# A change to a kernel

A Trainium2 kernel in Tile for eight cores. Each change is traced through the code before it is run; then its result is given, and at the end why.

## The inputs

From the reference program:

~~~python
kernel_name = 'mk_decoder_postln_d1_seqx_r8_69216d'
~~~

The reference program's inputs, by name, type and shape, before any split over the cores:

~~~text
x: bfloat16 [2, 256, 256]
ctx_2048: bfloat16 [2, 512, 256]
L0_attn_W_q: bfloat16 [256, 256]
L0_attn_W_kv: bfloat16 [256, 256]
L0_attn_W_o: bfloat16 [256, 256]
L0_xattn_wq: bfloat16 [256, 2048]
L0_xattn_wk: bfloat16 [256, 512]
L0_xattn_wv: bfloat16 [256, 512]
L0_xattn_wo: bfloat16 [2048, 256]
L0_xattn_wk_ctx: bfloat16 [256, 512]
L0_xattn_wv_ctx: bfloat16 [256, 512]
L0_xattn_q_norm_w: bfloat16 [128]
L0_xattn_k_norm_w: bfloat16 [128]
L0_ffn_w_gate: bfloat16 [1024, 256]
L0_ffn_w_up: bfloat16 [1024, 256]
L0_ffn_w_down: bfloat16 [256, 1024]
~~~

## The kernel

This version passes the check below. Lines that stand in the diff are not repeated here, as marked.

~~~python
import numpy as np
import ml_dtypes
from concourse import mybir
import concourse.bass as bass
BF = mybir.dt.bfloat16
F32 = mybir.dt.float32
U16 = mybir.dt.uint16
I32 = mybir.dt.int32
AF = mybir.ActivationFunctionType
ALU = mybir.AluOpType
AX = mybir.AxisListType
GROUPS = [list(range(8))]
NEG = -1.0e30
SAFE = 60.0
def input_shard_spec():
    g = ("core_a", "core_b")
    r = ("core_a", "core_b", "hbm")
    return {
        "x": ("hbm", None, None),
        "ctx_2048": ("hbm", None, None),
        "L0_xattn_wq": (None, g),
        "L0_xattn_wk": (None, g),
        "L0_xattn_wv": (None, g),
        "L0_xattn_wk_ctx": (None, g),
        "L0_xattn_wv_ctx": (None, g),
        "L0_xattn_wo": (g, None),
        "L0_ffn_w_gate": (r, None),
        "L0_ffn_w_up": (r, None),
        "L0_ffn_w_down": (None, r),
    }
def _tables():
    n = np.arange(16)
    ang = 2 * np.pi * np.outer(np.arange(8), n) / 16
    cos, sin, alt = np.cos(ang), np.sin(ang), (-1.0) ** n
    ua = np.sqrt(2) / 4 * cos
    ua[0] = 0.25
    ub = -np.sqrt(2) / 4 * sin
    ub[0] = alt / 4
    g1 = cos / 16
    g2 = -cos / 16
    g2[0] = alt / 16
    g3 = -sin / 16
    ft = np.zeros((128, 192))
    gd = np.zeros((2, 128, 128))
    bo = np.zeros((128, 128))
    for h in range(8):
        c = slice(16 * h, 16 * h + 16)
        fa = slice(8 * h, 8 * h + 8)
        fb = slice(64 + 8 * h, 72 + 8 * h)
        ft[c, fa] = ua.T
        ft[c, fb] = ub.T
        ft[c, 128 + 8 * h:136 + 8 * h] = ua.T
        gd[0, fa, c], gd[0, fb, c] = g1, g2
        gd[1, fa, c], gd[1, fb, c] = g3, g3
        for u in (fa, fb):
            for w in (fa, fb):
                bo[u, w] = 1
    ident = np.eye(128)
    ones = np.ones((128, 128))
    tri = np.triu(ones)
    c1 = np.concatenate([ident, ft], 1)
    cen = np.eye(256) - 1.0 / 256
    cen = cen.reshape(2, 128, 256).transpose(1, 0, 2).reshape(128, 512)
    c1b = np.concatenate([tri, ones, bo, gd[0].T, gd[1].T], 1)
    inv = 1.0 / 10000.0 ** (np.arange(0, 128, 2) / 128)
    fr = np.outer(inv, np.arange(256))
    cs = np.concatenate([np.cos(fr)] * 2, 0)
    sn = np.concatenate([np.sin(fr), -np.sin(fr)], 0)
# ... lines 69 to 110 stand in the diff
    d1, d1b, dc, d2 = (nc.inline_tensor(t, name=f"tab{i}") for i, t in enumerate(_tables()))
    V, S, G, T = nc.vector, nc.scalar, nc.gpsimd, nc.tensor
    ET = mybir.EngineType
    ORDERED = {ET.PE, ET.Activation, ET.DVE}
    I = ins
    with tc.sbuf_pool(name="sb", bufs=1) as sb, tc.sbuf_pool(name="rot", bufs=3) as rot, \
            tc.psum_pool(name="pa", bufs=4) as pa, tc.psum_pool(name="pc", bufs=2) as pcl, tc.psum_pool(name="psc", bufs=2) as psc:
        def st(shape, dt, name):
            return sb.tile(shape, dt, name=name)
        def A(shape, dt, name):
            return pa.tile(shape, dt, name=name, tag="a")
        def C(shape, dt, name):
            return pcl.tile(shape, dt, name=name, tag="c")
        def Q(shape, dt, name):
            return psc.tile(shape, dt, name=name, tag="s")
        def load(eng, shape, src, name):
            t = st(shape, BF, name)
            eng.dma_start(out=t[:], in_=src)
            return t
        kp = lambda ap: ap.rearrange("(k p) d -> p k d", p=128)
        S.preload_act_table_set("natural_log_exp_and_others")
        x_nat = load(nc.sync, [128, 2, 256], kp(I["x"][0]), "x_nat")
        c1 = load(nc.scalar, [128, 320], d1[:, :], "c1")
        wq0 = load(nc.sync, [128, 2, 256], kp(I["L0_attn_W_q"][:, :]), "wq0")
        wkv0 = load(nc.scalar, [128, 2, 256], kp(I["L0_attn_W_kv"][:, :]), "wkv0")
        c1b = load(nc.sync, [128, 640], d1b[:, :], "c1b")
        ctx = load(nc.gpsimd, [128, 4, 256], kp(I["ctx_2048"][0]), "ctx")
        wo0 = load(nc.sync, [128, 2, 256], kp(I["L0_attn_W_o"][:, :]), "wo0")
        cen = load(nc.sync, [128, 512], dc[:, :], "cen")
        wkvc = st([128, 2, 256], BF, "wkvc")
        nc.sync.dma_start(out=wkvc[:, :, 0:128], in_=kp(I["L0_xattn_wk_ctx"][:, :]))
        nc.sync.dma_start(out=wkvc[:, :, 128:256], in_=kp(I["L0_xattn_wv_ctx"][:, :]))
# ... lines 143 to 149 stand in the diff
        nc.sync.dma_start(out=wkv[:, :, 128:256], in_=kp(I["L0_xattn_wv"][:, :]))
        wffn = st([128, 768], BF, "wffn")
        nc.sync.dma_start(out=wffn[:, 0:256], in_=I["L0_ffn_w_gate"][:, :])
        nc.sync.dma_start(out=wffn[:, 256:512], in_=I["L0_ffn_w_up"][:, :])
        nc.sync.dma_start(out=wffn[:, 512:768].rearrange("p (k c) -> p k c", k=2), in_=kp(I["L0_ffn_w_down"][:, :]))
        wo = load(nc.gpsimd, [128, 4, 256], kp(I["L0_xattn_wo"][:, :]), "wo")
        ident = c1[:, 0:128]
        ft = c1[:, 128:320]
        tri = c1b[:, 0:128]
        ones = c1b[:, 128:256]
        bones = c1b[:, 256:384]
        gm = (c1b[:, 384:512], c1b[:, 512:640])
        cenv = cen[:].rearrange("p (k c) -> p k c", k=2)
        cosT = c2[:, 0:256]
        sinT = c2[:, 256:512]
        maskT = c2[:, 512:640]
# ... lines 166 to 171 stand in the diff
        V.memset(eps6[:], 1e-6)
        va = st([128, 6, 129], BF, "va")
        V.memset(va[:, :, 128:129], 1.0)
        def rsqrt(dst, src, tag, bias=None, scale=1.0, mid=F32):
            l = rot.tile(list(dst.shape), mid, name=f"ln{tag}")
            if bias is None:
                S.activation(out=l[:], in_=src, func=AF.Ln, scale=scale)
            else:
                S.activation(out=l[:], in_=src, func=AF.Ln, bias=bias[0:dst.shape[0], :], scale=scale)
            return S.activation(out=dst, in_=l[:], func=AF.Exp, scale=-0.5)
        tok = lambda t: slice(t * 128, (t + 1) * 128)
        front = tc.manual_schedule(engines=ORDERED)
        front.__enter__()
        xT_p = A([128, 2, 256], BF, "xT_p")
        for k in range(2):
            for t in range(2):
                T.transpose(xT_p[:, k, tok(t)], x_nat[:, t, k * 128:(k + 1) * 128], ident)
        xT = st([128, 2, 256], BF, "xT")
        V.tensor_copy(out=xT[:], in_=xT_p[:])
        wpq = st([128, 2, 256], BF, "wpq")
        wq_p = A([128, 2, 256], F32, "wpq_p")
        for m in range(2):
            for k in range(2):
                T.matmul(wq_p[:, m, k * 128:(k + 1) * 128], lhsT=wq0[:, k, m * 128:(m + 1) * 128], rhs=ft[:, 0:128], start=True, stop=True)
        S.copy(out=wpq[:], in_=wq_p[:])
        wpk = st([128, 2, 384], BF, "wpk")
        for m in range(2):
            w_p = A([128, 384], F32, "wpk_p")
            for k in range(2):
                T.matmul(w_p[:, k * 192:(k + 1) * 192], lhsT=wkv0[:, k, m * 128:(m + 1) * 128], rhs=ft, start=True, stop=True)
            V.tensor_copy(out=wpk[:, m, :], in_=w_p[:])
        kvh = st([128, 2, 2, 192], BF, "kvh")
        ssk = st([128, 2, 2, 8], F32, "ssk")
        rsk1 = st([128, 2, 2, 8], F32, "rsk1")
        rsT = st([128, 2, 256], BF, "rsT")
# ... lines 207 to 233 stand in the diff
                                in1=rsk1[:, t, k].unsqueeze(1).unsqueeze(3).broadcast_to([128, 3, 8, 8]), op=ALU.mult)
            V.tensor_tensor(out=q1T[:, t], in0=q1_p[t][:], in1=rsT[:, t].rearrange("p (o t) -> p o t", o=2), op=ALU.mult)
        def s1_scan(t):
            kc = Q([128, 2, 2, 128], F32, "kc_p")
            for j in range(2):
                for k in range(2):
                    c = slice(j * 64, j * 64 + 128)
                    if t == 0:
                        T.matmul(kc[:, j, k, :], lhsT=kvh[:, 0, k, c], rhs=tri, start=True, stop=True)
# ... lines 243 to 249 stand in the diff
        def s1_res(t):
            p = A([128, 2, 128], F32, "xc_p")
            xc_p[t] = p
            for o in range(2):
                for k in range(2):
                    T.matmul(p[:, o, :], lhsT=cenv[:, k, o * 128:(o + 1) * 128], rhs=xT[:, k, tok(t)], start=(o == 0 and k == 0), stop=False)
        def s1_out(t):
            p = xc_p[t]
            for o in range(2):
# ... lines 259 to 264 stand in the diff
            for o in range(2):
# ... lines 266 to 296 stand in the diff
            wc = C([128, 2], F32, "wc_p")
            for j in range(2):
                T.matmul(wc[:, j:j + 1], lhsT=nw[0:1, j, :], rhs=ident[0:1, 0:1], start=True, stop=True)
            V.tensor_copy(out=wcol[:, 0:2], in_=wc[:])
# ... lines 301 to 324 stand in the diff
            V.tensor_reduce(out=wm[:], in_=nw[:], axis=AX.X, op=ALU.max, apply_absolute_value=True)
            bound = st([1, 1], F32, "bound")
            V.tensor_tensor(out=bound[:], in0=wm[:, 0:1], in1=wm[:, 1:2], op=ALU.mult)
            V.tensor_scalar(out=flag[:], in0=bound[:], scalar1=float(128.0 ** 0.5), scalar2=SAFE, op0=ALU.mult, op1=ALU.is_gt)
# ... lines 329 to 379 stand in the diff
            sT = Q([128, 4, 128], F32, "sT")
            diag = c == 4 + t
# ... lines 382 to 388 stand in the diff
            for h in range(4):
                T.matmul(ob[t][h // 2][:, h % 2, :], lhsT=pT[t][:, c, h, :], rhs=va[:, c, :], start=(c == 0 and h % 2 == 0), stop=(c == 4 + t and h % 2 == 1))
        def finish(t):
            on = rot.tile([128, 4, 128], BF, name="on")
            op = C([128, 4, 128], BF, "oT_p")
            rl = rot.tile([128, 2, 2], F32, name="rl")
            for g in (1, 0):
                V.reciprocal(out=rl[:, g, :], in_=ob[t][g][:, :, 128])
            V.tensor_tensor(out=on[:, 0:2, :], in0=ob[t][0][:, :, 0:128], in1=rl[:, 0, :].unsqueeze(2).broadcast_to([128, 2, 128]), op=ALU.mult)
            for h in (2, 3):
                S.activation(out=on[:, h, :], in_=ob[t][1][:, h - 2, 0:128], func=AF.Copy, scale=rl[:, 1, h - 2:h - 1])
            for h in range(4):
                T.transpose(op[:, h, :], on[:, h, :], ident)
            V.tensor_copy(out=oT[:, :, tok(t)], in_=op[:])
        send = st([128, 8, 2, 32], BF, "send")
        pp = {}
        def wo_res(t):
            pp[t] = C([128, 2, 128], F32, "wo_p")
            for o in range(2):
                T.matmul(pp[t][:, o, :], lhsT=qident, rhs=x1T[:, o, tok(t)], start=o == 0, stop=False)
        def wo_out(t):
            for o in range(2):
# ... lines 411 to 418 stand in the diff
                    V.tensor_copy(out=dst, in_=src)
        wfq = st([128, 768], BF, "wfq")
        wsend = st([128, 768], BF, "wsend")
        wall = st([128, 8, 768], BF, "wall")
        def share_weights():
# ... lines 424 to 430 stand in the diff
            V.tensor_scalar(out=wsend[:, 512:768], in0=wt[:, 512:768], scalar1=wd[:], scalar2=None, op0=ALU.add)
# ... lines 432 to 491 stand in the diff
            cc.remote_dma_broadcast_einops(wall[:], wsend[:], remote_sem=recv, repeat="R p f -> S p R f")
            cc.wait_inc(recv, 16, acquire=[wall[:]])
        _, (unsafe,) = nc.values_load_multi_w_load_instructions(
            flag[:], engines=[ET.PE, ET.Activation, ET.DVE, ET.Pool, ET.SP],
# ... lines 496 to 506 stand in the diff
            for t in range(2):
                nk = 5 + t
                for h in range(4):
                    sc0 = Q([128, 512], F32, "sc0")
                    sc1 = Q([128, 256], F32, "sc1")
                    q = qT[:, t, h, :]
                    T.matmul(sc0[:], lhsT=q, rhs=kn[:, 0:512], start=True, stop=True)
                    n1 = (nk - 4) * 128
                    T.matmul(sc1[:, 0:n1], lhsT=q, rhs=kn[:, 512:nk * 128], start=True, stop=False)
                    T.matmul(sc1[:, n1 - 128:n1], lhsT=ident, rhs=mask, start=False, stop=True)
                    m2 = rot.tile([128, 2], F32, name="m2")
                    V.tensor_reduce(out=m2[:, 0:1], in_=sc0[:], axis=AX.X, op=ALU.max)
                    V.tensor_reduce(out=m2[:, 1:2], in_=sc1[:, 0:n1], axis=AX.X, op=ALU.max)
                    nm = rot.tile([128, 1], F32, name="nm")
                    V.tensor_reduce(out=nm[:], in_=m2[:], axis=AX.X, op=ALU.max, negate=True)
                    pr = rot.tile([128, 768], BF, name="pr")
                    l2 = rot.tile([128, 2], F32, name="l2")
                    S.activation(out=pr[:, 0:512], in_=sc0[:], func=AF.Exp, bias=nm[:], accum_out=l2[:, 0:1])
                    S.activation(out=pr[:, 512:512 + n1], in_=sc1[:, 0:n1], func=AF.Exp, bias=nm[:], accum_out=l2[:, 1:2])
                    ll = rot.tile([128, 1], F32, name="ll")
                    V.tensor_reduce(out=ll[:], in_=l2[:], axis=AX.X, op=ALU.add)
                    rl = rot.tile([128, 1], F32, name="rl2")
                    V.reciprocal(out=rl[:], in_=ll[:])
                    V.tensor_scalar(out=pr[:, 0:nk * 128], in0=pr[:, 0:nk * 128], scalar1=rl[:], scalar2=None, op0=ALU.mult)
                    ptp = C([128, 768], BF, "pT_p")
                    for c in range(nk):
                        T.transpose(ptp[:, c * 128:(c + 1) * 128], pr[:, c * 128:(c + 1) * 128], ident)
                    p2 = rot.tile([128, 768], BF, name="p2")
                    V.tensor_copy(out=p2[:, 0:nk * 128], in_=ptp[:, 0:nk * 128])
                    op = A([128, 128], F32, "o2_p")
                    for c in range(nk):
                        T.matmul(op[:], lhsT=va[:, c, 0:128], rhs=p2[:, c * 128:(c + 1) * 128], start=c == 0, stop=c == nk - 1)
                    S.copy(out=oT[:, h, tok(t)], in_=op[:])
            for t in range(2):
                wo_res(t)
                wo_out(t)
        got = st([128, 2, 8, 32], BF, "got")
        with tc.collective(replica_groups=GROUPS, shared_outs=[got[:]], sems=1) as cc:
            (recv,) = cc.sems
            cc.remote_dma_broadcast_einops(got[:], send[:], remote_sem=recv, rearrange="R p S o j -> S p o R j")
# ... lines 547 to 608 stand in the diff
~~~

## The check

Each version is built for the chip and then run in the instruction-level simulator with its race detector on. The run must end, and the outputs must be finite and agree with the reference within bounds. A version can fail by a data race, a semaphore race, a deadlock, NaN or inf, wrong values, a read of memory that it has not written, or a refusal by the build. The simulator fills memory that was never written with NaN and refuses most reads of bytes that still belong to an earlier tile. Tile gives a tile its slot at its first write; tiles of one tag take their slots in the order in which the code first writes them, while other ready work may be reordered; a deadlock over slots is found when the kernel is built.

## Change 1, to the kernel above

~~~diff
--- before.py
+++ after.py
@@ -69,42 +69,46 @@
     i = np.arange(128)
     maskT = np.where(i[:, None] > i[None, :], NEG, 0.0)
     perm = np.roll(ident, 64, axis=0)
-    c2 = np.concatenate([cs, sn, maskT, maskT.T, 0.25 * ident, perm], 1)
+    blk = np.zeros((128, 128))
+    for q in range(128):
+        blk[(q % 4) * 32 + q // 4, q] = 1
+    c2 = np.concatenate([cs, sn, maskT, maskT.T, 0.25 * ident, perm, blk], 1)
     bf = ml_dtypes.bfloat16
     return c1.astype(bf), c1b.astype(bf), cen.astype(bf), c2.astype(bf)
-def _quant(nc, pool, parts, mfrac, maxn, bcast_eng, tag):
+def _quant(nc, pool, x, o, nr, mfrac, maxn, tag, spread, eng=None, am=None):
     v = nc.vector
+    eng = eng or v
     kk = 1.5 * 2.0 ** 7 * 2.0 ** -mfrac
     lim = maxn / 4
-    st = []
-    for n, (x, o) in enumerate(parts):
-        P, w = x.shape
-        nb = w // 32
-        mk = lambda s, nm: pool.tile(s, BF, name=f"{nm}{tag}{n}")
-        st.append(dict(x=x.rearrange("p (b c) -> p b c", c=32), o=o.rearrange("p (b c) -> p b c", c=32),
-                       am=mk([P, nb], "am"), pw=mk([P, nb], "pw"), iv=mk([P, nb], "iv"),
-                       xn=mk([P, nb, 32], "xn"), ex=mk([P, nb, 32], "ex"), t=mk([P, nb, 32], "tq"),
-                       bc=lambda z, P=P, nb=nb: z[:].unsqueeze(2).broadcast_to([P, nb, 32])))
-    for s in st:
-        v.tensor_reduce(out=s["am"][:], in_=s["x"], axis=AX.X, op=ALU.max, apply_absolute_value=True)
-    for s in st:
-        v.tensor_scalar(out=s["pw"][:].bitcast(U16), in0=s["am"][:].bitcast(U16), scalar1=0x7F80, scalar2=None, op0=ALU.bitwise_and)
-    for s in st:
-        v.tensor_scalar(out=s["iv"][:].bitcast(U16), in0=s["pw"][:].bitcast(U16), scalar1=-1.0, scalar2=float(0x7F00), op0=ALU.mult, op1=ALU.add)
-    for s in st:
-        bcast_eng.tensor_tensor(out=s["xn"][:], in0=s["x"], in1=s["bc"](s["iv"]), op=ALU.mult)
-    for s in st:
-        v.tensor_scalar(out=s["xn"][:], in0=s["xn"][:], scalar1=lim, scalar2=-lim, op0=ALU.min, op1=ALU.max)
-    for s in st:
-        v.tensor_scalar(out=s["ex"][:].bitcast(U16), in0=s["xn"][:].bitcast(U16), scalar1=0x7F80, scalar2=None, op0=ALU.bitwise_and)
-    for s in st:
-        v.tensor_scalar(out=s["ex"][:], in0=s["ex"][:], scalar1=0.25, scalar2=kk, op0=ALU.max, op1=ALU.mult)
-    for s in st:
-        v.tensor_tensor(out=s["t"][:], in0=s["xn"][:], in1=s["ex"][:], op=ALU.add)
-    for s in st:
-        v.tensor_tensor(out=s["t"][:], in0=s["t"][:], in1=s["ex"][:], op=ALU.subtract)
-    for s in st:
-        bcast_eng.tensor_tensor(out=s["o"], in0=s["t"][:], in1=s["bc"](s["pw"]), op=ALU.mult)
+    P, w = x.shape
+    mk = lambda s, nm: pool.tile(s, BF, name=f"{nm}{tag}")
+    cb = lambda z: z.rearrange("p (r c b) -> p r c b", r=nr, b=4)
+    bc = lambda z: z.rearrange("p (r b c) -> p r b c", r=nr, b=4)
+    blocks = lambda z: cb(z).rearrange("p r c b -> p r b c") if spread else bc(z)
+    if am is None:
+        am = mk([P, nr, 4], "am")
+        first = lambda: v.tensor_reduce(out=am[:], in_=blocks(x), axis=AX.X, op=ALU.max, apply_absolute_value=True)
+    else:
+        first = None
+    pw, iv, xn, ex, t = mk([P, nr, 4], "pw"), mk([P, nr, 4], "iv"), mk([P, w], "xn"), mk([P, w], "ex"), mk([P, w], "tq")
+    def scaled(dst, src, z, dst_spread):
+        if spread:
+            return eng.tensor_tensor(out=cb(dst), in0=cb(src), in1=z[:].unsqueeze(2).broadcast_to([P, nr, 32, 4]), op=ALU.mult)
+        d = cb(dst).rearrange("p r c b -> p r b c") if dst_spread else bc(dst)
+        return eng.tensor_tensor(out=d, in0=bc(src), in1=z[:].unsqueeze(3).broadcast_to([P, nr, 4, 32]), op=ALU.mult)
+    u = lambda z: z[:].bitcast(U16)
+    return dict(
+        am=first,
+        pw=lambda: v.tensor_scalar(out=u(pw), in0=u(am), scalar1=0x7F80, scalar2=None, op0=ALU.bitwise_and),
+        iv=lambda: v.tensor_scalar(out=u(iv), in0=u(pw), scalar1=-1.0, scalar2=float(0x7F00), op0=ALU.mult, op1=ALU.add),
+        xn=lambda: scaled(xn[:], x, iv, False),
+        cl=lambda: v.tensor_scalar(out=xn[:], in0=xn[:], scalar1=lim, scalar2=-lim, op0=ALU.min, op1=ALU.max),
+        mk=lambda: v.tensor_scalar(out=u(ex), in0=u(xn), scalar1=0x7F80, scalar2=None, op0=ALU.bitwise_and),
+        mx=lambda: v.tensor_scalar(out=ex[:], in0=ex[:], scalar1=0.25, scalar2=kk, op0=ALU.max, op1=ALU.mult),
+        ad=lambda: v.tensor_tensor(out=t[:], in0=xn[:], in1=ex[:], op=ALU.add),
+        sb=lambda: v.tensor_tensor(out=t[:], in0=t[:], in1=ex[:], op=ALU.subtract),
+        ou=lambda: scaled(o, t[:], pw, True),
+    )
 def kernel(tc, ins, outs):
     nc = tc.nc
     out = outs[0]
@@ -143,7 +147,7 @@
         nw = st([1, 2, 128], BF, "nw")
         nc.sync.dma_start(out=nw[:, 0, :], in_=I["L0_xattn_q_norm_w"][:].partition_broadcast(1))
         nc.sync.dma_start(out=nw[:, 1, :], in_=I["L0_xattn_k_norm_w"][:].partition_broadcast(1))
-        c2 = load(nc.sync, [128, 1024], d2[:, :], "c2")
+        c2 = load(nc.sync, [128, 1152], d2[:, :], "c2")
         wq = load(nc.gpsimd, [128, 2, 512], kp(I["L0_xattn_wq"][:, :]), "wq")
         wkv = st([128, 2, 256], BF, "wkv")
         nc.sync.dma_start(out=wkv[:, :, 0:128], in_=kp(I["L0_xattn_wk"][:, :]))
@@ -166,6 +170,7 @@
         mask = c2[:, 640:768]
         qident = c2[:, 768:896]
         perm = c2[:, 896:1024]
+        blk = c2[:, 1024:1152]
         eps5 = st([128, 1], F32, "eps5")
         V.memset(eps5[:], 1e-5)
         eps6 = st([128, 1], F32, "eps6")
@@ -207,27 +212,33 @@
         q1T = st([128, 2, 2, 128], BF, "q1T")
         prod = st([128, 2, 2, 2, 128], BF, "prod")
         q1_p, kv_p, ssT_p = [], [], []
-        def s1_proj(t):
+        def s1_q(t):
             p = A([128, 2, 128], F32, "q1_p")
             q1_p.append(p)
             for o in range(2):
                 for k in range(2):
                     T.matmul(p[:, o, :], lhsT=wpq[:, k, o * 128:(o + 1) * 128], rhs=xT[:, k, tok(t)], start=k == 0, stop=k == 1)
+        def s1_kv(t):
             p = A([128, 2, 192], F32, "kv1_p")
             kv_p.append(p)
             for k in range(2):
                 T.matmul(p[:], lhsT=xT[:, k, tok(t)], rhs=wpk[:, k, :], start=k == 0, stop=k == 1)
+        def s1_sq(t):
             sqT = rot.tile([128, 256], BF, name="sqT")
             S.activation(out=sqT[:], in_=q1_p[t][:].rearrange("p o t -> p (o t)"), func=AF.Square)
             sq = rot.tile([128, 2, 128], F32, name="sq")
-            S.activation(out=sq[:], in_=p[:, :, 0:128], func=AF.Square)
+            S.activation(out=sq[:], in_=kv_p[t][:, :, 0:128], func=AF.Square)
+            s1_sqs[t] = sq
             ss = Q([128, 256], F32, "ssT_p")
             ssT_p.append(ss)
             T.matmul(ss[:], lhsT=bones, rhs=sqT[:], start=True, stop=True)
-            V.tensor_reduce(out=ssk[:, t], in_=sq[:].rearrange("p k (a h c) -> p k h a c", a=2, h=8), axis=AX.XY, op=ALU.add)
-        def s1_norm(t):
+        s1_sqs = {}
+        def s1_red(t):
+            V.tensor_reduce(out=ssk[:, t], in_=s1_sqs[t][:].rearrange("p k (a h c) -> p k h a c", a=2, h=8), axis=AX.XY, op=ALU.add)
+        def s1_rs(t):
             rsqrt(rsk1[:, t], ssk[:, t], "s1")
             rsqrt(rsT[:, t], ssT_p[t][:], "qT")
+        def s1_norm(t):
             for k in range(2):
                 V.tensor_tensor(out=kvh[:, t, k].rearrange("p (a h c) -> p a h c", a=3, h=8),
                                 in0=kv_p[t][:, k].rearrange("p (a h c) -> p a h c", a=3, h=8),
@@ -243,7 +254,10 @@
                     else:
                         T.matmul(kc[:, j, k, :], lhsT=kvh[:, 0, k, c], rhs=ones, start=True, stop=False)
                         T.matmul(kc[:, j, k, :], lhsT=kvh[:, 1, k, c], rhs=tri, start=False, stop=True)
-            V.tensor_tensor(out=prod[:, t], in0=kc[:], in1=q1T[:, t].unsqueeze(1).broadcast_to([128, 2, 2, 128]), op=ALU.mult)
+            kcs[t] = kc
+        kcs = {}
+        def s1_prod(t):
+            V.tensor_tensor(out=prod[:, t], in0=kcs[t][:], in1=q1T[:, t].unsqueeze(1).broadcast_to([128, 2, 2, 128]), op=ALU.mult)
         x1T = st([128, 2, 256], BF, "x1T")
         mm = st([128, 2, 2, 256], BF, "mm")
         xc_p = {}
@@ -259,6 +273,8 @@
                 for j in range(2):
                     for k in range(2):
                         T.matmul(p[:, o, :], lhsT=mm[:, j, k, o * 128:(o + 1) * 128], rhs=prod[:, t, j, k, :], start=False, stop=(o == 1 and j == 1 and k == 1))
+        def s1_var(t):
+            p = xc_p[t]
             sq = rot.tile([128, 2, 128], BF, name="sqx")
             S.activation(out=sq[:], in_=p[:], func=AF.Square)
             v = Q([128, 128], F32, "var_p")
@@ -266,31 +282,36 @@
                 T.matmul(v[:], lhsT=ones, rhs=sq[:, o, :], start=o == 0, stop=o == 1)
             rstd = rot.tile([128, 128], F32, name="rstd1")
             rsqrt(rstd[:], v[:], "x1", bias=eps5, scale=1.0 / 256)
+            rstd1[t] = rstd
+        rstd1 = {}
+        def s1_apply(t):
+            p, rstd = xc_p[t], rstd1[t]
             V.tensor_tensor(out=x1T[:, :, tok(t)], in0=p[:], in1=rstd[:].unsqueeze(1).broadcast_to([128, 2, 128]), op=ALU.mult)
-        def mix():
+        woT = st([128, 2, 256], BF, "woT")
+        def mix1():
             woT_p = C([128, 2, 256], F32, "woT_p")
             for k in range(2):
                 for o in range(2):
                     T.matmul(woT_p[:, k, :], lhsT=wo0[:, o, k * 128:(k + 1) * 128], rhs=cenv[:, o, :], start=o == 0, stop=o == 1)
-            woT = st([128, 2, 256], BF, "woT")
-            S.copy(out=woT[:], in_=woT_p[:])
+            V.tensor_copy(out=woT[:], in_=woT_p[:])
+        def mix2():
             for j in range(2):
                 m_p = C([128, 2, 256], F32, "mm_p")
                 for k in range(2):
                     T.matmul(m_p[:, k, :], lhsT=gm[j], rhs=woT[:, k, :], start=True, stop=True)
-                if j:
-                    V.tensor_copy(out=mm[:, j], in_=m_p[:])
-                else:
-                    S.copy(out=mm[:, j], in_=m_p[:])
+                S.copy(out=mm[:, j], in_=m_p[:])
         kT = st([128, 768], BF, "kT")
-        rsk = st([128, 6], F32, "rsk")
+        rsk = st([128, 2], F32, "rsk")
         cT = st([128, 2, 512], BF, "cT")
         def ctx_T():
             for k in range(2):
                 cp = C([128, 512], BF, "cT_p")
                 for t in range(4):
                     T.transpose(cp[:, tok(t)], ctx[:, t, k * 128:(k + 1) * 128], ident)
-                V.tensor_copy(out=cT[:, k, :], in_=cp[:])
+                cps[k] = cp
+        cps = {}
+        def ctx_Tc(k):
+            V.tensor_copy(out=cT[:, k, :], in_=cps[k][:])
         wcol = st([128, 3], F32, "wcol")
         tabs = st([128, 4, 256], BF, "tabs")
         def norm_tables():
@@ -301,24 +322,32 @@
             V.tensor_scalar(out=wcol[:, 2:3], in0=wc[:, 0:1], scalar1=float(128.0 ** -0.5), scalar2=None, op0=ALU.mult)
         def rope_tables():
             for j, w in enumerate((2, 1)):
-                V.tensor_scalar(out=tabs[:, 2 * j], in0=cosT, scalar1=wcol[:, w:w + 1], scalar2=None, op0=ALU.mult)
-                V.tensor_scalar(out=tabs[:, 2 * j + 1], in0=sinT, scalar1=wcol[:, w:w + 1], scalar2=None, op0=ALU.mult)
-        def ctx_kv():
+                G.tensor_scalar(out=tabs[:, 2 * j], in0=cosT, scalar1=wcol[:, w:w + 1], scalar2=1.0, op0=ALU.mult, op1=ALU.mult)
+                G.tensor_scalar(out=tabs[:, 2 * j + 1], in0=sinT, scalar1=wcol[:, w:w + 1], scalar2=1.0, op0=ALU.mult, op1=ALU.mult)
+        cx = {}
+        def ctx_k():
             p = C([128, 512], F32, "ck_p")
             for k in range(2):
                 T.matmul(p[:], lhsT=wkvc[:, k, 0:128], rhs=cT[:, k, :], start=k == 0, stop=k == 1)
             sq = st([128, 512], BF, "sqc")
             S.activation(out=sq[:], in_=p[:], func=AF.Square)
-            S.activation(out=kT[:, 0:512], in_=p[:], func=AF.Copy, scale=wcol[:, 1:2])
+            ps = Q([128, 512], F32, "cs_p")
+            T.matmul(ps[:], lhsT=ones, rhs=sq[:], start=True, stop=True)
+            cx.update(p=p, ps=ps)
+        def ctx_ln():
+            cx["ln"] = st([128, 512], F32, "lnc")
+            S.activation(out=cx["ln"][:], in_=cx["ps"][:], func=AF.Ln, bias=eps6[:], scale=1.0 / 128)
+        def ctx_exp():
+            cx["rs"] = st([128, 512], BF, "rsc")
+            S.activation(out=cx["rs"][:], in_=cx["ln"][:], func=AF.Exp, scale=-0.5)
+        def ctx_kT():
+            V.scalar_tensor_tensor(out=kT[:, 0:512], in0=cx["p"][:], scalar=wcol[:, 1:2], in1=cx["rs"][:], op0=ALU.mult, op1=ALU.mult)
+        def ctx_v():
             pv = C([128, 4, 128], F32, "cv_p")
             for t in range(4):
                 for k in range(2):
                     T.matmul(pv[:, t, :], lhsT=cT[:, k, tok(t)], rhs=wkvc[:, k, 128:256], start=k == 0, stop=k == 1)
             V.tensor_copy(out=va[:, 0:4, 0:128], in_=pv[:])
-            ps = C([128, 4], F32, "cs_p")
-            for t in range(4):
-                T.matmul(ps[:, t:t + 1], lhsT=sq[:, tok(t)], rhs=ones[:, 0:1], start=True, stop=True)
-            rsqrt(rsk[:, 0:4], ps[:], "c", bias=eps6, scale=1.0 / 128)
         flag = st([1, 1], I32, "flag")
         def bound_flag():
             wm = st([1, 2], F32, "wm")
@@ -329,51 +358,59 @@
         qT = st([128, 2, 4, 128], BF, "qT")
         oT = st([128, 4, 256], BF, "oT")
         qp, kvp, sqs, rsq, tabq = {}, {}, {}, {}, {}
-        def proj(t):
+        bc4 = lambda z: z.unsqueeze(1).broadcast_to([128, 4, 128])
+        def proj_q(t):
             p = A([128, 4, 128], F32, "q_p")
             qp[t] = p
             for h in range(4):
                 for k in range(2):
                     T.matmul(p[:, h, :], lhsT=wq[:, k, h * 128:(h + 1) * 128], rhs=x1T[:, k, tok(t)], start=k == 0, stop=k == 1)
+        def proj_kv(t):
             r = A([128, 4, 128], F32, "kv_p")
             kvp[t] = r
             for k in range(2):
                 T.matmul(r[:, 0, :], lhsT=wkv[:, k, 0:128], rhs=x1T[:, k, tok(t)], start=k == 0, stop=k == 1)
             for k in range(2):
                 T.matmul(r[:, 1, :], lhsT=x1T[:, k, tok(t)], rhs=wkv[:, k, 128:256], start=k == 0, stop=k == 1)
+        def proj_sq(t):
             sq = rot.tile([128, 4, 128], BF, name="sqq")
-            S.activation(out=sq[:], in_=p[:], func=AF.Square)
+            S.activation(out=sq[:], in_=qp[t][:], func=AF.Square)
             sk = rot.tile([128, 128], BF, name="sqk")
-            S.activation(out=sk[:], in_=r[:, 0, :], func=AF.Square)
+            S.activation(out=sk[:], in_=kvp[t][:, 0, :], func=AF.Square)
             sqs[t] = (sq, sk)
+        def proj_ssq(t):
+            ss = (Q if t == 0 else C)([128, 4, 128], F32, "ssq_p")
+            T.matmul(ss[:], lhsT=ones, rhs=sqs[t][0][:], start=True, stop=True)
+            rsq[t] = ss
+        def proj_rs(t):
+            rs = rot.tile([128, 512], BF, name="rsq")
+            rsqrt(rs[:], rsq[t][:].rearrange("p h t -> p (h t)"), "q", bias=eps6, scale=1.0 / 128)
+            rsq[t] = rs
+        def proj_rope(t):
             ta = rot.tile([128, 4, 128], BF, name="ta")
             tb = rot.tile([128, 4, 128], BF, name="tb")
-            bc = lambda z: z.unsqueeze(1).broadcast_to([128, 4, 128])
-            V.tensor_tensor(out=ta[:], in0=p[:], in1=bc(tabs[:, 0, tok(t)]), op=ALU.mult)
-            V.tensor_tensor(out=tb[:], in0=p[:], in1=bc(tabs[:, 1, tok(t)]), op=ALU.mult)
+            V.tensor_tensor(out=ta[:], in0=qp[t][:], in1=bc4(tabs[:, 0, tok(t)]), op=ALU.mult)
+            V.tensor_tensor(out=tb[:], in0=qp[t][:], in1=bc4(tabs[:, 1, tok(t)]), op=ALU.mult)
+            acc = C([128, 4, 128], F32, "acc_p")
+            T.matmul(acc[:], lhsT=ident, rhs=ta[:], start=True, stop=False)
+            T.matmul(acc[:], lhsT=perm, rhs=tb[:], start=False, stop=True)
+            tabq[t] = acc
+        def proj_k(t):
+            r = kvp[t]
             ka = rot.tile([128, 128], BF, name="ka")
             kb = rot.tile([128, 128], BF, name="kb")
             V.tensor_tensor(out=ka[:], in0=r[:, 0, :], in1=tabs[:, 2, tok(t)], op=ALU.mult)
             V.tensor_tensor(out=kb[:], in0=r[:, 0, :], in1=tabs[:, 3, tok(t)], op=ALU.mult)
-            tabq[t] = (ta, tb, ka, kb)
-        def proj2(t):
-            sq, sk = sqs[t]
-            ta, tb, ka, kb = tabq[t]
-            r = kvp[t]
-            ss = C([128, 4, 128], F32, "ssq_p")
-            T.matmul(ss[:], lhsT=ones, rhs=sq[:], start=True, stop=True)
-            rs = rot.tile([128, 512], BF, name="rsq")
-            rsqrt(rs[:], ss[:].rearrange("p h t -> p (h t)"), "q", bias=eps6, scale=1.0 / 128)
-            acc = C([128, 4, 128], F32, "acc_p")
-            T.matmul(acc[:], lhsT=ident, rhs=ta[:], start=True, stop=False)
-            T.matmul(acc[:], lhsT=perm, rhs=tb[:], start=False, stop=True)
             T.matmul(r[:, 2, :], lhsT=ident, rhs=ka[:], start=True, stop=False)
             T.matmul(r[:, 2, :], lhsT=perm, rhs=kb[:], start=False, stop=True)
-            T.matmul(r[:, 3, 0:1], lhsT=sk[:], rhs=ones[:, 0:1], start=True, stop=True)
-            S.copy(out=va[:, 4 + t, 0:128], in_=r[:, 1, :])
-            V.tensor_tensor(out=qT[:, t], in0=acc[:], in1=rs[:].rearrange("p (h t) -> p h t", h=4), op=ALU.mult)
-            V.tensor_copy(out=kT[:, 512 + t * 128:640 + t * 128], in_=r[:, 2, :])
-            rsqrt(rsk[:, 4 + t:5 + t], r[:, 3, 0:1], "k", bias=eps6, scale=1.0 / 128)
+            T.matmul(r[:, 3, 0:1], lhsT=sqs[t][1][:], rhs=ones[:, 0:1], start=True, stop=True)
+        def proj_qT(t):
+            V.tensor_tensor(out=qT[:, t], in0=tabq[t][:], in1=rsq[t][:].rearrange("p (h t) -> p h t", h=4), op=ALU.mult)
+        def proj_kT(t):
+            V.tensor_copy(out=kT[:, 512 + t * 128:640 + t * 128], in_=kvp[t][:, 2, :])
+        def proj_v(t):
+            S.copy(out=va[:, 4 + t, 0:128], in_=kvp[t][:, 1, :])
+            rsqrt(rsk[:, t:t + 1], kvp[t][:, 3, 0:1], "k", bias=eps6, scale=1.0 / 128)
         pT = [st([128, 5 + t, 4, 128], BF, f"pT{t}") for t in range(2)]
         ob = {}
         def score(t, c):
@@ -382,7 +419,7 @@
             T.matmul(sT[:], lhsT=kT[:, c * 128:(c + 1) * 128], rhs=qT[:, t], start=True, stop=not diag)
             if diag:
                 T.matmul(sT[:], lhsT=ident, rhs=maskT.unsqueeze(1).broadcast_to([128, 4, 128]), start=False, stop=True)
-            S.activation(out=pT[t][:, c], in_=sT[:], func=AF.Exp, scale=rsk[:, c:c + 1])
+            S.activation(out=pT[t][:, c], in_=sT[:], func=AF.Exp, scale=rsk[:, c - 4:c - 3] if c >= 4 else 1.0)
         def av(t, c):
             if c == 0:
                 ob[t] = [A([128, 2, 129], F32, "o_p") for _ in range(2)]
@@ -411,8 +448,8 @@
                 for h in range(4):
                     T.matmul(pp[t][:, o, :], lhsT=wo[:, h, o * 128:(o + 1) * 128], rhs=oT[:, h, tok(t)], start=False, stop=(o == 1 and h == 3))
             for o in range(2):
-                dst = send[:, 4 * t:4 * t + 4, o, :]
-                src = pp[t][:, o, :].rearrange("p (s j) -> p s j", s=4)
+                dst = send[:, :, o, 16 * t:16 * t + 16]
+                src = pp[t][:, o, :].rearrange("p (j s) -> p s j", s=8)
                 if o:
                     S.copy(out=dst, in_=src)
                 else:
@@ -424,7 +461,7 @@
             wt = C([128, 768], BF, "wt_p")
             for j in range(6):
                 T.transpose(wt[:, j * 128:(j + 1) * 128], wfq[:, j * 128:(j + 1) * 128], ident)
-            V.tensor_copy(out=wsend[:, 0:512], in_=wt[:, 0:512])
+            V.tensor_copy(out=wsend[:, 0:512].rearrange("p (k c b) -> p k b c", k=4, b=4), in_=wt[:, 0:512].rearrange("p (k b c) -> p k b c", k=4, b=4))
             wd = st([128, 1], F32, "wd")
             V.tensor_reduce(out=wd[:], in_=wt[:, 512:768], axis=AX.X, op=ALU.add)
             V.tensor_scalar(out=wd[:], in0=wd[:], scalar1=-1.0 / 256, scalar2=None, op0=ALU.mult)
@@ -432,60 +469,107 @@
         def centre_wo():
             ws = st([128, 4], F32, "ws")
             V.tensor_reduce(out=ws[:], in_=wo[:], axis=AX.X, op=ALU.add)
-            V.tensor_scalar(out=ws[:], in0=ws[:], scalar1=-1.0 / 256, scalar2=None, op0=ALU.mult)
-            for h in range(4):
-                V.tensor_scalar(out=wo[:, h, :], in0=wo[:, h, :], scalar1=ws[:, h:h + 1], scalar2=None, op0=ALU.add)
-        s1_proj(0)
-        s1_proj(1)
+            wm4 = st([128, 4], BF, "wm4")
+            V.tensor_scalar(out=wm4[:], in0=ws[:], scalar1=1.0 / 256, scalar2=None, op0=ALU.mult)
+            G.tensor_tensor(out=wo[:], in0=wo[:], in1=wm4[:].unsqueeze(2).broadcast_to([128, 4, 256]), op=ALU.subtract)
+        wqs = _quant(nc, sb, wffn[:], wfq[:], 6, 1, 6.0, "w", False, eng=G)
+        s1_q(0)
+        s1_kv(0)
+        s1_sq(0)
+        mix1()
+        s1_red(0)
+        s1_q(1)
+        s1_kv(1)
+        s1_rs(0)
+        s1_sq(1)
+        mix2()
         s1_norm(0)
-        mix()
         s1_scan(0)
+        s1_red(1)
+        ctx_T()
+        s1_prod(0)
+        s1_res(0)
+        s1_rs(1)
+        norm_tables()
+        rope_tables()
+        ctx_Tc(0)
+        ctx_Tc(1)
+        s1_out(0)
+        s1_var(0)
         s1_norm(1)
-        s1_res(0)
-        s1_out(0)
         s1_scan(1)
-        ctx_T()
-        norm_tables()
-        bound_flag()
-        rope_tables()
+        ctx_k()
+        s1_prod(1)
         s1_res(1)
+        s1_apply(0)
+        wqs["am"]()
+        wqs["pw"]()
+        wqs["iv"]()
+        wqs["xn"]()
+        proj_q(0)
+        proj_kv(0)
+        ctx_ln()
         s1_out(1)
-        ctx_kv()
-        proj(0)
-        proj2(0)
-        _quant(nc, sb, [(wffn[:], wfq[:])], 1, 6.0, G, "w")
-        share_weights()
-        proj(1)
+        proj_sq(0)
+        proj_ssq(0)
+        ctx_exp()
+        proj_rs(0)
+        proj_rope(0)
+        proj_k(0)
+        ctx_kT()
+        s1_var(1)
+        proj_qT(0)
+        proj_kT(0)
+        ctx_v()
+        proj_v(0)
+        s1_apply(1)
         score(0, 0)
         score(0, 1)
-        proj2(1)
+        proj_q(1)
+        proj_kv(1)
+        proj_sq(1)
+        proj_ssq(1)
         av(0, 0)
         score(0, 2)
+        proj_rope(1)
+        proj_k(1)
+        proj_rs(1)
         av(0, 1)
         score(0, 3)
+        proj_qT(1)
+        proj_kT(1)
+        wqs["cl"]()
+        wqs["mk"]()
+        wqs["mx"]()
+        wqs["ad"]()
+        wqs["sb"]()
+        wqs["ou"]()
         av(0, 2)
         score(0, 4)
+        proj_v(1)
         av(0, 3)
         score(1, 0)
-        centre_wo()
         av(0, 4)
         score(1, 1)
         finish(0)
+        centre_wo()
         av(1, 0)
         score(1, 2)
+        share_weights()
         av(1, 1)
         score(1, 3)
-        wo_res(0)
-        wo_out(0)
         av(1, 2)
         score(1, 4)
         av(1, 3)
         score(1, 5)
+        wo_res(0)
+        wo_out(0)
         av(1, 4)
         av(1, 5)
         wo_res(1)
         finish(1)
         wo_out(1)
+        bound_flag()
         front.__exit__(None, None, None)
         with tc.collective(replica_groups=GROUPS, shared_outs=[wall[:]], sems=1) as cc:
             (recv,) = cc.sems
@@ -496,11 +580,12 @@
             min_val=0, max_val=1, skip_runtime_bounds_check_because="the flag is the result of a comparison")
         with tc.If(unsafe != 0):
             kn = st([128, 768], BF, "kn")
-            for c in range(6):
+            V.tensor_copy(out=kn[:, 0:512], in_=kT[:, 0:512])
+            for c in (4, 5):
                 tp = C([128, 128], BF, "kn_p")
                 T.transpose(tp[:], kT[:, c * 128:(c + 1) * 128], ident)
                 kr = rot.tile([128, 128], BF, name="kr")
-                V.tensor_scalar(out=kr[:], in0=tp[:], scalar1=rsk[:, c:c + 1], scalar2=None, op0=ALU.mult)
+                V.tensor_scalar(out=kr[:], in0=tp[:], scalar1=rsk[:, c - 4:c - 3], scalar2=None, op0=ALU.mult)
                 tp = C([128, 128], BF, "kn_p")
                 T.transpose(tp[:], kr[:], ident)
                 V.tensor_copy(out=kn[:, c * 128:(c + 1) * 128], in_=tp[:])
@@ -547,62 +632,82 @@
             cc.wait_inc(recv, 16, acquire=[got[:]])
         back = tc.manual_schedule(engines=ORDERED)
         back.__enter__()
-        def zero_mean_norm(src, dst, tag):
+        def inv_std(src, tag):
             junk = rot.tile([64, 256], BF, name=f"junk{tag}")
             ss = rot.tile([64, 1], F32, name=f"ss{tag}")
             S.activation(out=junk[:], in_=src, func=AF.Square, accum_out=ss[:])
             rstd = rot.tile([64, 1], F32, name=f"rstd{tag}")
-            last = rsqrt(rstd[:], ss[:], f"l{tag}", bias=eps5, scale=1.0 / 256)
-            V.tensor_scalar(out=dst, in0=src, scalar1=rstd[:], scalar2=None, op0=ALU.mult)
-            return last
+            rsqrt(rstd[:], ss[:], f"l{tag}", bias=eps5, scale=1.0 / 256)
+            return rstd
         px = A([64, 256], F32, "x2_p")
         for o in range(2):
             for r in range(4):
-                T.matmul(px[:, o * 128:(o + 1) * 128], lhsT=got[:, o, 2 * r:2 * r + 2, :].rearrange("p r j -> p (r j)"), rhs=ident, start=r == 0, stop=r == 3)
+                T.matmul(px[:, o * 128:(o + 1) * 128], lhsT=got[:, o, 2 * r:2 * r + 2, :].rearrange("p r j -> p (r j)"), rhs=blk, start=r == 0, stop=r == 3)
+        amr = st([64, 2, 4], F32, "amr")
+        V.tensor_reduce(out=amr[:], in_=px[:].rearrange("p (r c b) -> p r b c", r=2, b=4), axis=AX.X, op=ALU.max, apply_absolute_value=True)
+        rstd = inv_std(px[:], "2")
+        S.preload_act_table_set("silu_and_others")
         x2 = st([64, 256], BF, "x2")
-        zero_mean_norm(px[:], x2[:], "2")
-        S.preload_act_table_set("silu_and_others")
         xq = st([64, 256], BF, "xq")
-        _quant(nc, sb, [(x2[:, k * 128:(k + 1) * 128], xq[:, k * 128:(k + 1) * 128]) for k in range(2)], 3, 7.5, V, "x")
+        amx = st([64, 2, 4], BF, "amx")
+        half = lambda z, k: z[:, k * 128:(k + 1) * 128]
+        qx = [_quant(nc, sb, half(x2, k), half(xq, k), 1, 3, 7.5, f"x{k}", True, am=amx[:, k:k + 1, :]) for k in range(2)]
+        V.tensor_scalar(out=amx[:], in0=amr[:], scalar1=rstd[:], scalar2=None, op0=ALU.mult)
+        V.tensor_scalar(out=half(x2, 0), in0=half(px, 0), scalar1=rstd[:], scalar2=None, op0=ALU.mult)
+        for k in range(2):
+            qx[k]["pw"]()
+        V.tensor_scalar(out=half(x2, 1), in0=half(px, 1), scalar1=rstd[:], scalar2=None, op0=ALU.mult)
+        for z in ("iv", "xn", "cl", "mk", "mx", "ad", "sb", "ou"):
+            for k in range(2):
+                qx[k][z]()
         xqT = st([128, 2, 64], BF, "xqT")
         xqp = C([128, 2, 64], BF, "xqT_p")
+        py = C([64, 256], F32, "y_p")
         for k in range(2):
-            T.transpose(xqp[:, k, :], xq[:, k * 128:(k + 1) * 128], ident[0:64, 0:64])
-            V.tensor_copy(out=xqT[:, k, :], in_=xqp[:, k, :])
-        py = C([64, 256], F32, "y_p")
-        T.matmul(py[:], lhsT=ident[0:64, 0:64], rhs=x2[:], start=True, stop=False)
+            T.transpose(xqp[:, k, :], half(xq, k), ident[0:64, 0:64])
+        V.tensor_copy(out=xqT[:, 0, :], in_=xqp[:, 0, :])
+        S.copy(out=xqT[:, 1, :], in_=xqp[:, 1, :])
+        T.matmul(py[:], lhsT=ident[0:64, 0:64], rhs=x2[:].rearrange("p (r c b) -> p r b c", r=2, b=4), start=True, stop=False)
         hh = st([128, 2, 256], BF, "hh")
         hq = st([128, 2, 256], BF, "hq")
         sg = st([128, 2, 256], BF, "sg")
+        pu = {}
         for c in range(2):
             pg = A([128, 256], F32, "g_p")
-            pu = A([128, 256], F32, "u_p")
-            for j, p in enumerate((pg, pu)):
+            pu[c] = A([128, 256], F32, "u_p")
+            for j, p in enumerate((pg, pu[c])):
                 for hf in range(2):
                     r0 = hf * 4 + 2 * c
                     for k in range(2):
                         T.matmul(p[hf * 64:(hf + 1) * 64, :].rearrange("p (r i) -> p r i", r=2), lhsT=xqT[:, k, :],
                                  rhs=wall[:, r0:r0 + 2, j * 256 + k * 128:j * 256 + (k + 1) * 128], start=k == 0, stop=k == 1)
             S.activation(out=sg[:, c], in_=pg[:], func=AF.Silu)
-            V.tensor_tensor(out=hh[:, c], in0=pu[:], in1=sg[:, c], op=ALU.mult)
         S.preload_act_table_set("natural_log_exp_and_others")
-        _quant(nc, sb, [(hh[:, c], hq[:, c]) for c in range(2)], 3, 7.5, V, "h")
+        qh = [_quant(nc, sb, hh[:, c], hq[:, c], 2, 3, 7.5, f"h{c}", True) for c in range(2)]
+        for c in range(2):
+            qh[c]["hh"] = lambda c=c: V.tensor_tensor(out=hh[:, c], in0=pu[c][:], in1=sg[:, c], op=ALU.mult)
+        for w in "0hh 0am 1hh 0pw 1am 0iv 1pw 0xn 1iv 0cl 1xn 0mk 1cl 0mx 1mk 0ad 1mx 0sb 1ad 0ou 1sb 1ou".split():
+            qh[int(w[0])][w[1:]]()
         hT = st([128, 2, 2, 128], BF, "hT")
+        hp = [A([128, 2, 128], BF, "hT_p") for _ in range(2)]
         for c in range(2):
-            hp = A([128, 2, 128], BF, "hT_p")
             for j in range(2):
-                T.transpose(hp[:, j, :], hq[:, c, j * 128:(j + 1) * 128], ident)
-            V.tensor_copy(out=hT[:, c], in_=hp[:])
+                T.transpose(hp[c][:, j, :], hq[:, c, j * 128:(j + 1) * 128], ident)
+            S.copy(out=hT[:, c, 0], in_=hp[c][:, 0])
+            if c:
+                V.tensor_copy(out=hT[:, c, 1], in_=hp[c][:, 1])
+            else:
+                S.copy(out=hT[:, c, 1], in_=hp[c][:, 1])
             for j in range(2):
                 for hf in range(2):
                     T.matmul(py[:], lhsT=hT[:, c, j, hf * 64:(hf + 1) * 64], rhs=wall[:, hf * 4 + 2 * c + j, 512:768], start=False, stop=(c == 1 and j == 1 and hf == 1))
+        rstd = inv_std(py[:], "3")
         x3 = st([64, 256], BF, "x3")
-        zero_mean_norm(py[:], x3[:], "3")
+        V.tensor_scalar(out=x3[:], in0=py[:], scalar1=rstd[:], scalar2=None, op0=ALU.mult)
         back.__exit__(None, None, None)
         every = st([64, 8, 256], BF, "every")
         with tc.collective(replica_groups=GROUPS, shared_outs=[every[:]], sems=1) as cc:
             (recv,) = cc.sems
             cc.remote_dma_broadcast_einops(every[:], x3[:], remote_sem=recv, repeat="R p f -> S p R f")
             cc.wait_inc(recv, 16, acquire=[every[:]])
-        for b, eng in enumerate((nc.sync, nc.scalar)):
-            eng.dma_start(out=out[b].rearrange("(r j) f -> j r f", r=8), in_=every[b * 32:(b + 1) * 32])
+        nc.sync.dma_start(out=out[:, :, :].flatten().rearrange("(p r f) -> p r f", r=8, f=256), in_=every[:])
~~~

### Trace

1. The diff in order, altered places only.
 - `_tables`: adds `blk`; `c2` goes from 1024 to 1152 columns.
 - `_quant`: becomes a dict of one-instruction lambdas; tiles `am/pw/iv/xn/ex/tq` per tag.
 - Loads: `c2` is 1152 wide, and `blk = c2[:, 1024:1152]`.
 - `s1_proj` is split into `s1_q`, `s1_kv`, `s1_sq`, `s1_red`, `s1_rs` (tags "a", "s"); `s1_prod`, `s1_var` and `s1_apply` are split off.
 - `mix` becomes `mix1`/`mix2` (tag "c"). `rsk` shrinks to `[128, 2]`.
 - `ctx_T` keeps its two "c" tiles in `cps`; the copies move to `ctx_Tc(k)`.
 - `rope_tables` goes to GpSimd; `ctx_kv` is split, with `cs_p` on tag "s".
 - `proj`/`proj2` are split; `ssq_p` is on "s" for t=0 and "c" for t=1.
 - `send`, `wsend`, `centre_wo`: layout and engine changes.
 - The front call list is reordered.
 - The unsafe branch normalises only chunks 4 and 5.
 - Back part: `amr`, spread blocks, interleaved quantisation, one output DMA.

2. Tables and `blk`. The widths sum to 256+256+128·5 = 1152, if `cs` and `sn` are 256 wide as `cosT`/`sinT` index them; the load has 1152. The DMA of `c2` writes the bytes before `rhs=blk` reads them. Closed.

3. `rsk` width. `rsqrt(rsk[:, t:t + 1], ...)` writes columns 0 and 1. `score` reads `rsk[:, c - 4:c - 3]` only for c≥4: c=4 gives column 0, c=5 gives column 1. For c<4 the scale is 1.0, because `ctx_kT` has already multiplied `rsc` into `kT`. The unsafe branch reads the same two columns. Closed.

4. Engine legality. `G.tensor_scalar` reads `cosT`, `sinT` and `wcol`, all SBUF; `G.tensor_tensor` in `centre_wo` has SBUF operands. The Trainium skill's PSUM page bars GpSimd from PSUM, and none is touched here. `V.scalar_tensor_tensor` takes one tensor from PSUM, `cx["p"]`, and `rsc` from SBUF, which is within the one-PSUM-input rule. Closed.

5. Tag "s" slots, bufs=2, in the new call order: `ssT0`, `ssT1`, `kc0`, `var0`, `kc1`, `cs_p`, `ssq0`, `var1`, then the score tiles.
 - `kc0` needs `ssT0` read: `s1_rs(0)` is earlier.
 - `var0` needs `ssT1` read: `s1_rs(1)` is earlier.
 - `kc1` needs `s1_prod(0)`: earlier.
 - `cs_p` needs the Ln in `s1_var(0)`: earlier.
 - `ssq0` needs `s1_prod(1)`: earlier.
 - `var1` needs `ctx_ln`: earlier.
 Each release stands before the next first write, so this tag is clean.

6. Tag "a", bufs=4. After the four preparation tiles come `q1_0`, `kv_0`, `q1_1`, `kv_1`, `xc0`, `xc1`, `q_0`, `kv_0`, `q_1`, `kv_1`, then two `o_p` per t.
 - `xc0` follows `s1_norm(0)`, the last reader of `q1_0` and `kv_0`; `xc1` uses the other slot freed there.
 - `q_0` and `kv_0` follow `s1_norm(1)`.
 - `q_1` follows `s1_apply(0)`, and `kv_1` follows `s1_apply(1)`.
 - `av(0, 0)` follows `proj_rope(0)` and `proj_v(0)`; `av(1, 0)` follows `proj_v(1)`.
 No blockage.

7. Tag "c", `tc.psum_pool(name="pc", bufs=2)`. First writes in code order: `woT_p`, `mm_p`(0), `mm_p`(1), `cT_p`(0), `cT_p`(1), `wc_p`, `ck_p`, `acc_p`(0), `cv_p`, and so on.
 - `mm_p`(1) takes the slot of `woT_p`, released by the copy in `mix1`, earlier. Fine.
 - `cT_p`(0) and `cT_p`(1) take the slots of the two `mm_p`, released by `S.copy(out=mm[:, j], ...)`. Fine.
 After `ctx_T()` both slots hold `cps[0]` and `cps[1]`. Their only reader is `V.tensor_copy(out=cT[:, k, :], in_=cps[k][:])` in `ctx_Tc`.

8. Question: who writes tag "c" next, and do the two copies come before that? The list reads `ctx_T()`, `s1_prod(0)`, `s1_res(0)`, `s1_rs(1)`, `norm_tables()`, `rope_tables()`, `ctx_Tc(0)`, `ctx_Tc(1)`. `norm_tables` begins with `wc = C([128, 2], F32, "wc_p")`, whose first write is `T.matmul(wc[:, j:j + 1], ...)` with j=0. That is the third live tile on two slots. It needs `cps[0]` or `cps[1]` released, hence one of the `ctx_Tc` copies on VectorE.

9. Can those copies run first? The next line of `norm_tables` is `V.tensor_copy(out=wcol[:, 0:2], in_=wc[:])`, and a `V.tensor_scalar` on `wc` follows. Both are VectorE instructions standing before `ctx_Tc(0)`. The front is inside `tc.manual_schedule(engines=ORDERED)`, and `ORDERED` holds PE, Activation and DVE, so DVE keeps code order. The skill's PSUM page also states that the VectorE queue is strict FIFO. The cycle is:
 - the `wc` matmul waits for a "c" slot;
 - the slot waits for `ctx_Tc(0)` on DVE;
 - `ctx_Tc(0)` stands behind the `wcol` copy on DVE;
 - the `wcol` copy waits for the `wc` matmul.

10. Does anything break the cycle? The old `ctx_T` held the copy in its own loop, so each `cT_p` was released before `wc_p`; the new form lost that. Moving `rope_tables` to GpSimd does not help, since it reads `wcol` and comes after. A smaller tile does not share a slot: `wc_p` carries tag "c" and PSUM tiles pad to a bank. `s1_prod(0)`, `s1_res(0)` and `s1_rs(1)` touch tags "s" and "a" only. Nothing printed closes it.

11. The rest of tag "c": `acc_p`(0) after `wc_p`, `cv_p` after `ctx_kT`, `ssq_p`(1) after `proj_qT(0)`, `acc_p`(1) after `ctx_v`, `oT_p` after `proj_rs(1)`; later pairs also find a free slot. The cycle is at one place only.

12. Back part: `amx` is written by the `V.tensor_scalar` before `pw`; `hh` comes before `am` for each c in the interleaved string; `pu[c]` occupies "a" slots until its `hh`. The four tiles of g and u reuse slots of `px` and earlier ones; `px` is last read by the second-half `x2` multiply, earlier. The two `hT_p` follow the Silu reads and `hh`. No second fault appears.

13. Weighing: the riskiest point is `wc_p` as third tile on two "c" slots, with the releasing copies behind its own consumer on DVE. It holds on every schedule that respects `ORDERED`, and a slot cycle is found at the build, before any numerical result. The remaining doubt is how strictly `manual_schedule` fixes DVE order. The forecast is a deadlock.

Verdict before the run: it deadlocks (chance of passing: 7 in 100).

### Result

The version deadlocked.

~~~text
concourse.bass_interp.DeadlockException: Deadlock detected!
Tile wc_p_285 (needed by I-286, InstMatmult from kernel.py::320) is waiting for a slot of tag 'c' of pool 'pc' (bufs=2); all of that tag's slots are held by cT_p_263, cT_p_268.
If the tiles on a line above must be live at the same time, raise bufs= for their tag or give some of them another tag.
Core 0, ins I-287, InstMatmult from kernel.py::320 deadlocked waiting for instruction I-286, InstMatmult from kernel.py::320 to start in instruction I-287
Core 0, ins I-288, InstTensorCopy from kernel.py::321 deadlocked waiting for instruction I-287, InstMatmult from kernel.py::320 to complete in instruction I-288
Core 0, ins I-288, InstTensorCopy from kernel.py::321 deadlocked waiting for instruction I-286, InstMatmult from kernel.py::320 to complete in instruction I-288
Core 0, ins I-289, InstTensorScalarPtr from kernel.py::322 deadlocked waiting for instruction I-287, InstMatmult from kernel.py::320 to complete in instruction I-289
Core 0, ins I-289, InstTensorScalarPtr from kernel.py::322 deadlocked waiting for instruction I-286, InstMatmult from kernel.py::320 to complete in instruction I-289
Core 0, ins I-289, InstTensorScalarPtr from kernel.py::322 deadlocked waiting for instruction I-288, InstTensorCopy from kernel.py::321 to start in instruction I-289
Core 0, ins I-290, InstTensorScalarPtr from kernel.py::325 deadlocked waiting for instruction I-289, InstTensorScalarPtr from kernel.py::322 to complete in instruction I-290
Core 0, ins I-291, InstTensorScalarPtr from kernel.py::326 deadlocked waiting for instruction I-289, InstTensorScalarPtr from kernel.py::322 to complete in instruction I-291
Core 0, ins I-292, InstTensorScalarPtr from kernel.py::325 deadlocked waiting for instruction I-288, InstTensorCopy from kernel.py::321 to complete in instruction I-292
Core 0, ins I-293, InstTensorScalarPtr from kernel.py::326
~~~

## Trying a fix

Steps 8 to 10 already hold this fault: wc_p_285, needed by matmul I-286, waits for a slot of tag 'c', and cT_p_263 and cT_p_268 hold both. The wcol copy I-288 waits for that matmul and stands before both ctx_Tc copies on VectorE. The repair must put those copies ahead of norm_tables().

~~~diff
--- before.py
+++ after.py
@@ -491,8 +491,8 @@
         s1_res(0)
         s1_rs(1)
+        ctx_Tc(0)
+        ctx_Tc(1)
         norm_tables()
         rope_tables()
-        ctx_Tc(0)
-        ctx_Tc(1)
         s1_out(0)
         s1_var(0)
~~~

The two copies need only the transposes of ctx_T(), so VectorE can release both slots before wc_p is first written. After it, ck_p, acc_p, cv_p, ssq_p, oT_p, wt_p and wo_p each find a slot whose last reader stands earlier, and tags "a" and "s" keep their order. No tile or byte is added. The remaining risk is a race or wrong values in the new layouts, which the deadlock hid; the spread order and token order agree when recounted. Chance of passing: 87 in 100.

The patched version passed the check.

The patched version passes, so the new call order builds, and the check finds no race or wrong value behind the deadlock; it was not run on a chip. The patch cures the fault and keeps every split of the change. It gives up one thing: the `wcol` instructions on VectorE now stand behind both `ctx_Tc` copies. The try says that the repair must put both copies ahead of `norm_tables()`; that is stricter than the cycle asks. By step 8, `wc_p` needs one released slot, so by the printed order `ctx_Tc(0)` alone ahead of it would also break this cycle, as `ctx_Tc(1)` would still stand before `ck_p`; that form was not run.

## Why change 1 failed

The deciding rule is that a tile gets its slot at its first write and keeps it until its last use, read or write, is done. The first half stands in the check's text; the second is what the message's "held by" shows, and the repair, which changes only where the readers stand, agrees with it.

In the kernel before the change, `ctx_T` copied each `cp` to `cT` inside its own loop, ahead of `norm_tables()`.

On a chip. The build stops while the instructions are being ordered, so no program exists and nothing reaches a chip.

The trace in hindsight. The deciding steps 8 and 9 hold. Step 1 wrongly counts `s1_rs` among the parts of `s1_proj`: its two `rsqrt` calls were taken out of `s1_norm`. The cycle does not rest on that.

Step 13 left open how strictly `manual_schedule` fixes VectorE order. The build deadlocked, so the copies were not moved ahead of the `wcol` copy. Step 11's claim that the cycle is "at one place only" is supported by the patched version, which differs in that order alone and passes. Step 12's "No second fault appears" agrees with the same run.

To carry over. When a change splits a PSUM tile's evacuating copy from the function that fills it, list the first writes of that tag up to the copy's new place. In an engine-ordered block, a further tile of that tag closes a cycle when all the slots are held and every copy that could release one stands behind that tile's consumer on the same engine; one slot released earlier is enough to avoid it.
